# A change to a kernel

A Trainium2 kernel in raw Bass. Each change is traced through the code before it is run; then its result is given, and at the end why.

## The inputs

From the reference program:

~~~python
kernel_name = 'mk_flamingo_gated_d1_seqx_r8_32e749'
~~~

The reference program's inputs, by name, type and shape:

~~~text
x: float32 [16, 256, 128]
ctx_1024: float32 [16, 64, 128]
mask_1x1xSxS2_ik0: int32 [1, 1, 256, 64]
g_xattn: float32 [1]
g_ffn: float32 [1]
L0_xattn_wq: float32 [128, 128]
L0_xattn_bq: float32 [128]
L0_xattn_wk: float32 [128, 128]
L0_xattn_bk: float32 [128]
L0_xattn_wv: float32 [128, 128]
L0_xattn_bv: float32 [128]
L0_xattn_wo: float32 [128, 128]
L0_xattn_bo: float32 [128]
L0_ffn_router_w: float32 [128, 8]
L0_ffn_router_b: float32 [8]
L0_ffn_w1: float32 [8, 128, 1024]
L0_ffn_b1: float32 [8, 1024]
L0_ffn_w2: float32 [8, 512, 128]
L0_ffn_b2: float32 [8, 128]
~~~

## The kernel

This version passes the check below. Parts that the changes do not touch are left out, as marked.

~~~python
from contextlib import ExitStack
import concourse.bass as bass
from concourse import mybir
ALU = mybir.AluOpType
ACT = mybir.ActivationFunctionType
AX = mybir.AxisListType
F32 = mybir.dt.float32
F32R = mybir.dt.float32r
BF16 = mybir.dt.bfloat16
I32 = mybir.dt.int32
P = 128
MASKED = -(2.0 ** 100)
def need(eng, sem, value):
    if isinstance(value, int) and value <= 0:
        return
    eng.wait_ge(sem, value)
def gated_xattn_moe(nc, x, ctx_in, mask, g_xattn, g_ffn, wq, bq, wk, bk, wv, bv, wo, bo,
                    router_w, router_b, w1, b1, w2, b2, out):
    B, S, D = x.shape
    C = ctx_in.shape[1]
    H = 16
    DK = D // H
    E = router_w.shape[1]
    F2 = w1.shape[2]
    F = F2 // 2
    FB = F // P
    TB = S // P
    T = B * TB
    N = B * S
    G = 4
    HG = H // G
    SLOT = P // G
# ... lines 33 to 37 left out
    CT = T // CH
    FP = B // 2
    ROW = 2 * D + 8
    REGION = N + P
    FT = T + E - 1
    SPARE = FT - T
# ... lines 44 to 58 stand in the diff
    with ExitStack() as stack:
        def sb(name, shape, dt=F32):
            return stack.enter_context(nc.sbuf_tensor("sb_" + name, shape, dt))
        def sem(name):
            return stack.enter_context(nc.semaphore(name))
        ident = sb("ident", [P, P])
        identb = sb("identb", [P, P], BF16)
        before = sb("before", [P, P], BF16)
        ones_b = sb("ones_b", [P, P], BF16)
# ... lines 68 to 77 left out
        region0 = sb("region0", [P, E])
        region_int = sb("region_int", [P, E], I32)
        region_first = sb("region_first", [P, E])
# ... lines 81 to 96 left out
        tanh_g = sb("tanh_g", [P, 2])
        w_1 = sb("w_1", [P, E, F2])
# ... lines 99 to 102 left out
        xr = sb("xr", [P, T, ROW])
        ctx_sb = sb("ctx_sb", [P, B // 2, D])
        early = sb("early", [P, 4096])
        k4 = sb("k4", [P, B, HG, C])
# ... lines 107 to 117 left out
        qT = sb("qT", [P, B, S])
# ... lines 119 to 124 left out
        oT = sb("oT", [P, S])
        hold = sb("hold", [1, 1])
# ... lines 127 to 132 left out
        h2T = sb("h2T", [P, 2, S])
# ... lines 134 to 138 left out
        lbest = sb("lbest", [P, GT])
        onehot = sb("onehot", [P, T, E], BF16)
# ... lines 141 to 176 stand in the diff
        psB = [bank(f"B{g}") for g in range(G)]
        psO = bank("O")
        psY = bank("Y")
        psO16 = psO[:, :].bitcast(BF16)
        shift_parts = shift[:, :, :].rearrange("p t (g x) -> p t g x", g=G)
        tops = top[:, :, :, :].rearrange("p a t (g h) -> p a t g h", g=G)
        psY16 = psY[:, :].bitcast(BF16)
        ctx_sem, mask_sem, wk_sem, wv_sem, wqk_sem, w_in, w_big = (
            sem(n) for n in ("ctx_sem", "mask_sem", "wk_sem", "wv_sem", "wqk_sem", "w_in", "w_big"))
        x_in = [sem(f"x_in{c}") for c in range(CH)]
        const_pool, const_dve = sem("const_pool"), sem("const_dve")
        pads_in = sem("pads_in")
# ... lines 189 to 193 left out
        tanh_done, bv_ready, bo_psum, bo_sum, bo_ready, b1_turned, b1_ready, b2_ready = (
# ... lines 195 to 199 left out
        a_psum, a_max, shift_hi, shift_ready, shift_psum, sm_ready = (
            sem(n) for n in ("a_psum", "a_max", "shift_hi", "shift_ready", "shift_psum", "sm_ready"))
        b_psum, p_ready, pv_done, inv_ready, o_ready = (
            sem(n) for n in ("b_psum", "p_ready", "pv_done", "inv_ready", "o_ready"))
        wo_psum, xb_ready, x2_ready, st2_done, mv2_ready, rstd2_ready, h_ready = (
            sem(n) for n in ("wo_psum", "xb_ready", "x2_ready", "st2_done", "mv2_ready", "rstd2_ready", "h_ready"))
        sigmoid_set = sem("sigmoid_set")
# ... lines 207 to 214 stand in the diff
        fx_psum, fx_ready, w1_ready, g_psum, a_psum2, sig_ready, hid_ready, y_psum, res_ready = (
            sem(n) for n in ("fx_psum", "fx_ready", "w1_ready", "g_psum", "a_psum2", "sig_ready", "hid_ready", "y_psum",
                             "res_ready"))
        W_IN = 8 * 16
# ... lines 219 to 230 stand in the diff
        @block.sync
        def _(sp):
            sp.dma_start(ctx_sb[:, :, :], ctx_in.rearrange("(a b) k d -> (b k) a d", b=2)).then_inc(ctx_sem, 16)
            sp.dma_start(w_k[:, :], wk).then_inc(wk_sem, 16)
            xv = x.rearrange("b (t p) d -> p (b t) d", p=P)
            for c in range(CH):
                sp.dma_start(xr[:, c * CT:(c + 1) * CT, 0:D], xv[:, c * CT:(c + 1) * CT, :]).then_inc(x_in[c], 16)
# ... lines 238 to 248 left out
            for i in range(W_PARTS):
                n = E // W_PARTS
                sp.dma_start(w_1[:, i * n:(i + 1) * n, :],
                             w1.rearrange("e d f -> d e f")[:, i * n:(i + 1) * n, :]).then_inc(w_big, 16)
                sp.dma_start(w_2[:, i * n:(i + 1) * n, :, :],
                             w2.rearrange("e (k p) d -> p e k d", p=P)[:, i * n:(i + 1) * n, :, :])\
                    .then_inc(w_big, 16)
            sp.wait_ge(const_pool, CONSTANTS)
# ... lines 257 to 275 stand in the diff
            pool.memset(ident[:, :], 0.0).then_inc(const_pool, 1)
            pool.wait_ge(const_pool, 1)
            pool.affine_select(out=ident[:, :], in_=ident[:, :], compare_op=ALU.not_equal, fill=1.0,
                               base=0, pattern=[[-1, P]], channel_multiplier=1).then_inc(const_pool, 1)
            pool.memset(before[:, :], 1.0).then_inc(const_pool, 1)
            pool.memset(pad_rows[:, :], 0.0).then_inc(const_pool, 1)
            pool.wait_ge(const_pool, 4)
            pool.affine_select(out=before[:, :], in_=before[:, :], compare_op=ALU.is_gt, fill=0.0,
                               base=0, pattern=[[1, P]], channel_multiplier=-1).then_inc(const_pool, 1)
            pool.iota(pad_rows[:, 2 * D:2 * D + 1].bitcast(I32), [[0, 1]], base=NO_TOKEN,
                      channel_multiplier=1).then_inc(const_pool, 1)
            pool.memset(ones_b[:, :], 1.0).then_inc(const_pool, 1)
            pool.memset(zero_e[:, :], 0.0).then_inc(const_pool, 1)
# ... lines 289 to 298 stand in the diff
                t0, t1 = c * CT, (c + 1) * CT
                pool.wait_ge(stats_done, 2 * CT * (c + 1))
                need(pool, rstd_ready, 2 * c)
                pool.tensor_scalar(neg1[:, :], mv1[:, t0:t1, 0], -1.0, None, ALU.mult).then_inc(rstd_step, 1)
                pool.tensor_scalar(ve1[:, :], mv1[:, t0:t1, 1], EPS, None, ALU.add).then_inc(rstd_step, 1)
# ... lines 304 to 309 left out
            def add_bias(b):
                pool.wait_ge(bo_ready, 1)
                need(pool, t_psum, b // 2 + 1)
                pool.tensor_tensor(xr[:, b * TB:(b + 1) * TB, 0:D], xr[:, b * TB:(b + 1) * TB, 0:D],
                                   bo_g[:, None, :].to_broadcast([P, TB, D]), ALU.add).then_inc(xb_ready, 1)
            def scatter(t):
                b = t // TB
                pool.wait_ge(pos_ready, routed_by[b] + 1)
                pool.wait_ge(h_ready, t + 1)
# ... lines 319 to 325 stand in the diff
                need(pool, h_ready, TB * (b - 1))
                need(pool, rstd2_ready, 2 * b)
                pool.tensor_scalar(neg2[:, :], mv2[:, par, :, 0], -1.0, None, ALU.mult).then_inc(rstd2_step, 1)
                pool.tensor_scalar(ve2[:, :], mv2[:, par, :, 1], EPS, None, ALU.add).then_inc(rstd2_step, 1)
                pool.wait_ge(rstd2_step, 2 * b + 2)
# ... lines 331 to 358 stand in the diff
                e = pool.value_load(tile_expert[0:1, t:t + 1], min_val=0, max_val=E - 1)
                k = t % NR
                pool.wait_ge(row_in[k], 16 * (t // NR + 1))
                pool.tensor_tensor(fr[:, k, 0:D], fr[:, k, 0:D],
                                   b2_g[:, bass.ds(e, 1), :].rearrange("p o d -> p (o d)"), ALU.add).then_inc(res_ready, 1)
            def store(t):
                u, k = t // NR, t % NR
                pool.wait_ge(fo_ready[k], u + 1)
# ... lines 367 to 380 stand in the diff
        def _(act):
            act.dma_start(mask_i[:, :, :], mask.rearrange("a b (t p) c -> p (a b t) c", p=P)).then_inc(mask_sem, 16)
# ... lines 383 to 438 left out
            def exps(i):
                need(act, pv_done, i)
                for g in range(G):
                    act.wait_ge(b_psum, G * i + g + 1)
                    act.activation(pT[:, g, :, :].rearrange("p a s -> p (a s)"), psB[g][:, :], ACT.Exp, scale=SCALE)\
                        .then_inc(p_ready, 1)
            def norm2(b):
                par = b % 2
                act.wait_ge(rstd2_ready, 2 * b + 2)
                for k in range(TB):
                    t = TB * b + k
                    act.activation(xr[:, t, D:2 * D], xr[:, t, 0:D], ACT.Identity, bias=nmr2[:, par, k:k + 1],
                                   scale=rstd2[:, par, k:k + 1]).then_inc(h_ready, 1)
            def logits_out(b):
                act.wait_ge(lg_psum, b + 1)
                act.activation(lg_raw[:, TB * b:TB * (b + 1), :].rearrange("p t e -> p (t e)"), psB[0][:, 0:TB * E], ACT.Copy)\
                    .then_inc(lg_ready, 1)
# ... lines 456 to 467 stand in the diff
                    logits_out(i - 3)
                if has(i - 2):
                    turn2_out(i - 2)
                if has(i - 2) and logits_at[i - 2] == i:
                    logits_out(i - 2)
                if has(i - 1):
# ... lines 474 to 491 stand in the diff
                act.wait_ge(g_psum, t + 1)
                for f in range(FB):
# ... lines 494 to 506 stand in the diff
            dve.memset(v_one[:, :], 0.0).then_inc(v_zero, 1)
            dve.wait_ge(v_zero, 2)
# ... lines 509 to 597 left out
            dve.tensor_copy(b1T[:, :, :].rearrange("p e k -> p (e k)"), psB[0][:, 0:E * F2 // P])\
                .then_inc(b1_ready, 1)
            dve.wait_ge(bo_sum, 1)
            dve.wait_ge(tanh_done, 1)
            dve.tensor_scalar(bo_g[:, :], bo_g[:, :], tanh_g[:, 0:1], None, ALU.mult).then_inc(bo_ready, 1)
            queries(7)
            dve.wait_ge(const_pool, CONSTANTS)
# ... lines 605 to 613 stand in the diff
                dve.reciprocal(inv[:, :], psO[:, S:2 * S]).then_inc(inv_ready, 1)
                dve.wait_ge(inv_ready, b + 1)
                need(dve, wo_psum, b)
                dve.tensor_tensor(oT[:, :], psO[:, 0:S], inv[:, :], ALU.mult).then_inc(o_ready, 1)
# ... lines 618 to 621 left out
            def add_residual(b):
                dve.wait_ge(wo_psum, b + 1)
                dve.wait_ge(xb_ready, b + 1)
                dve.scalar_tensor_tensor(out=xr[:, TB * b:TB * (b + 1), 0:D],
                                         in0=psY[:, 0:S].rearrange("p (t d) -> p t d", d=D),
                                         scalar=tanh_g[:, 0:1], in1=xr[:, TB * b:TB * (b + 1), 0:D],
                                         op0=ALU.mult, op1=ALU.add).then_inc(x2_ready, 1)
            def statistics2(b):
                dve.wait_ge(x2_ready, b + 1)
                for k in range(TB):
                    dve.bn_stats(st2[:, k, :], xr[:, TB * b + k, 0:D]).then_inc(st2_done, 1)
            def moments2(b):
                dve.wait_ge(st2_done, TB * (b + 1))
                need(dve, rstd2_ready, 2 * (b - 1))
                for k in range(TB):
                    dve.bn_aggr(mv2[:, b % 2, k, :], st2[:, k, :]).then_inc(mv2_ready, 1)
# ... lines 638 to 649 left out
            def choose(n):
                b0, b_end = GROUPS[n]
                t0, t1 = b0 * TB, b_end * TB
                nt = t1 - t0
                r = 7 * n
                dve.wait_ge(lg_ready, b_end)
                dve.tensor_tensor(lg[:, 0:nt, :], lg_raw[:, t0:t1, :], b_r[:, None, :].to_broadcast([P, nt, E]), ALU.add)\
                    .then_inc(route_dve, 1)
                dve.wait_ge(route_dve, r + 1)
                dve.tensor_reduce(lmax[:, 0:nt], lg[:, 0:nt, :], AX.X, ALU.max).then_inc(route_dve, 1)
                dve.wait_ge(route_dve, r + 2)
                dve.tensor_tensor(leq[:, 0:nt, :], lg[:, 0:nt, :], lmax[:, 0:nt, None].to_broadcast([P, nt, E]),
                                  ALU.is_equal).then_inc(route_dve, 1)
                dve.wait_ge(route_dve, r + 3)
                dve.tensor_tensor(lrev[:, 0:nt, :], leq[:, 0:nt, :], rev_expert[:, None, :].to_broadcast([P, nt, E]),
                                  ALU.mult).then_inc(route_dve, 1)
                dve.wait_ge(route_dve, r + 4)
                dve.tensor_reduce(lbest[:, 0:nt], lrev[:, 0:nt, :], AX.X, ALU.max).then_inc(route_dve, 1)
                dve.wait_ge(route_dve, r + 5)
                dve.tensor_tensor(onehot[:, t0:t1, :], lrev[:, 0:nt, :], lbest[:, 0:nt, None].to_broadcast([P, nt, E]),
                                  ALU.is_equal).then_inc(onehot_ready, 1)
            def place(n):
                b0, b_end = GROUPS[n]
                t0, t1 = b0 * TB, b_end * TB
                nt = t1 - t0
# ... lines 675 to 690 stand in the diff
                    maximum(i + 1, 0)
                if has(i - 1):
                    add_residual(i - 1)
                    statistics2(i - 1)
                    moments2(i - 1)
# ... lines 696 to 698 left out
                if has(i + 1):
                    maximum(i + 1, 1)
                if has(i + 1):
                    shift_high(i + 1)
                    shift_low(i + 1)
# ... lines 704 to 734 stand in the diff
                e = dve.value_load(tile_expert[0:1, t:t + 1], min_val=0, max_val=E - 1)
                dve.wait_ge(a_psum2, t + 1)
                need(dve, y_psum, t - 1)
                for f in range(FB):
                    dve.wait_ge(sig_ready, FB * t + f + 1)
                    dve.scalar_tensor_tensor(
                        out=hid[:, k, f * P:(f + 1) * P], in0=up_bank(k)[:, f * P:(f + 1) * P],
                        scalar=b1T[:, bass.ds(e, 1), f:f + 1].rearrange("p o f -> p (o f)"),
                        in1=sig[:, k, f * P:(f + 1) * P], op0=ALU.add, op1=ALU.mult).then_inc(hid_ready, 1)
            def finish(t):
                k = t % NR
                dve.wait_ge(y_psum, t + 1)
                dve.wait_ge(res_ready, t + 1)
# ... lines 748 to 763 stand in the diff
            pe.wait_ge(ctx_sem, 16)
            for c in range(2):
                for k in range(4):
                    last = pe.transpose((psO, psY)[c][:, k * P:(k + 1) * P], ctx_sb[:, 4 * c + k, :], ident[:, :])
                last.then_inc(ctx_psum, 1)
            pe.wait_ge(wk_sem, 32)
            for c in range(2):
                pe.wait_ge((ctx_evac, ctx_evac1)[c], 1)
                last = pe.matmul(psA[:, c * 512:(c + 1) * 512], w_k[:, :], ctxT[:, 8 * c:8 * c + 8, 0, :],
# ... lines 773 to 776 left out
            for t in range(TB):
                last = pe.transpose(psO16[:, t * P:(t + 1) * P], mask_b[:, t, :, :].rearrange("p a k -> p (a k)"),
# ... lines 779 to 816 left out
            def maxima(b, t):
# ... lines 818 to 824 left out
                for hf in range(2):
                    r = slice(C * hf, C * hf + C)
                    last = pe.matmul(psA[:, hf * 512:(hf + 1) * 512], maskT[r, t * P:(t + 1) * P],
                                     identb[r, None, C * hf:C * hf + C].to_broadcast([C, H2, C]), start=False, stop=True,
                                     tile_position=(C * hf, 0))
                last.then_inc(a_psum, 1)
            def scores(b):
                need(pe, p_ready, G * b)
                need(pe, lg_ready, b - 3)
                need(pe, t2_evac, b - 2)
                need(pe, region_ready, sum(at < b for at in place_at))
                if b == 0:
                    pe.wait_ge(bo_sum, 1)
                    pe.wait_ge(b1_ready, 1)
# ... lines 839 to 851 left out
            def subtract_maxima(b):
                pe.wait_ge(sm_ready, b + 1)
                for k in range(2):
                    for g in range(G):
                        r = slice(SLOT * g, SLOT * g + SLOT)
                        last = pe.matmul(psB[g][:, k * S:(k + 1) * S], shift_cols[r, k, :], sm[r, b % 2, :], start=False,
# ... lines 858 to 860 left out
            def values(b, c):
                pe.wait_ge(p_ready, G * (b + 1))
                need(pe, o_ready, b)
                for k in range(2):
                    for g in range(G):
                        c0 = 32 - 32 * k
                        kept = (v_st[:, b, g, c0:c0 + 32], v_one[:, c0:c0 + 32])[c]
                        last = pe.matmul(psO[SLOT * g:SLOT * g + SLOT, c * S:(c + 1) * S], kept, pT[:, g, k, :],
                                         start=(k == 0), stop=(k == 1), tile_position=(0, SLOT * g))
                return last
# ... lines 871 to 888 stand in the diff
                last.then_inc(lg_psum, 1)
            def ranks(n):
                b0, b_end = GROUPS[n]
                t0, t1 = b0 * TB, b_end * TB
                nt = t1 - t0
# ... lines 894 to 904 stand in the diff
            def shifts(b):
                pe.wait_ge(shift_ready, b + 1)
                need(pe, x2_ready, b - 1)
                for t in range(TB):
                    last = pe.transpose(psY16[:, t * P:(t + 1) * P], shift[:, t, :], identb[:, :])
                last.then_inc(shift_psum, 1)
# ... lines 911 to 921 stand in the diff
                    output(i - 1)
                if has(i - 3) and logits_at[i - 3] == i:
                    logits(i - 3)
                if has(i - 2):
                    turn2(i - 2)
# ... lines 927 to 931 left out
                if has(i):
                    values(i, 1)
                    values(i, 0).then_inc(pv_done, 1)
                if has(i - 2) and logits_at[i - 2] == i:
                    logits(i - 2)
                if has(i + 1):
                    scores(i + 1)
                    masks(i + 1)
# ... lines 940 to 957 stand in the diff
                        last = pe.matmul((up_bank, gate_bank)[c](k)[:, f * P:(f + 1) * P], w_1s[:, k, o:o + P], fxT[:, k, :], start=True, stop=True)
                    last.then_inc(done, 1)
# ... lines 960 to 966 stand in the diff
                                     w_2[:, bass.ds(e, 1), f:f + 1, :], start=(f == 0), stop=(f == FB - 1))
                last.then_inc(y_psum, 1)
            turn(0)
# ... lines 970 to 979 stand in the diff
        'L0_ffn_router_b', 'L0_ffn_w1', 'L0_ffn_b1', 'L0_ffn_w2', 'L0_ffn_b2']
# ... lines 981 to 996 left out
~~~

## The check

Each version is built for the chip and then run in the instruction-level simulator with its race detector on. The run must end, and the outputs must be finite and agree with the reference within bounds. A version can fail by a data race, a semaphore race, a deadlock, NaN or inf, wrong values, a read of memory that it has not written, or a refusal by the build. The simulator fills memory that was never written with NaN and refuses most reads of bytes that still belong to an earlier tile. The race detector takes semaphore waits and drains, with what follows from them, as order. Queue order serves between TensorE's matmuls and transposes, except in the row-tile case below; on another engine it does not order a compute instruction's write after an earlier compute instruction's read, whatever the distance. It also counts as data races, when nothing orders them, two engines on one PSUM bank and 32-partition quadrant, reads included; two matmuls from different row tiles of one tiling mode into one bank and quadrant; and two Pool instructions in which different Q7 cores both read or both write the same 16 partitions, the cores being counted from each operand's start partition. A wait on an engine's compute instruction covers its earlier compute instructions. Most reads of SBUF or PSUM bytes last written under another tensor's name are refused, padding included.

## Change 1, to the kernel above

~~~diff
--- before.py
+++ after.py
@@ -44,15 +44,21 @@
     ROWS = E * REGION + SPARE * P
     NO_TOKEN = 2 * N
     GT = 4 * TB
-    GROUPS = [(0, 3), (3, 6), (6, 9), (9, 11), (11, 12), (12, 14), (14, 15), (15, 16)]
+    GROUPS = [(0, 3), (3, 6), (6, 9), (9, 11), (11, 13), (13, 16)]
+    LAST_GROUP = len(GROUPS) - 1
+    EARLY = 3
+    ET = GROUPS[EARLY][1] * TB
+    T1 = (ET * P - E * (P - 1)) // P
+    T2 = FT - T1
     routed_by = {}
     for n, (b0, b1_) in enumerate(GROUPS):
         for b in range(b0, b1_):
             routed_by[b] = n
-    LATE = B - 3
+    LATE = B - 4
     logits_at = {b: b + (3 if b < LATE else 2) for b in range(B)}
     choose_at = [logits_at[b_end - 1] for b0, b_end in GROUPS]
     place_at = [n + 1 for n in choose_at]
+    choose_at[LAST_GROUP] = place_at[LAST_GROUP] = B + 9
     routed = nc.dram_tensor("routed_rows", (ROWS, ROW), F32, kind="Internal").ap()
     pad_block = routed[E * REGION:E * REGION + P, :].rearrange("(a b) r -> a (b r)", a=16)
     out_rows = out.rearrange("b s d -> (b s) d")
@@ -141,36 +147,36 @@
         slot = sb("slot", [P, GT, E])
         slot1 = sb("slot1", [P, GT, E])
         pos = sb("pos", [P, T], I32)
-        count = sb("count", [1, E])
-        ntile = sb("ntile", [1, E])
-        cum = sb("cum", [1, E])
         zero_e = sb("zero_e", [1, E])
-        jump = sb("jump", [1, E])
-        e_sum = sb("e_sum", [1, FT])
-        r_sum = sb("r_sum", [1, FT])
         tile_expert = sb("tile_expert", [1, FT], I32)
         tile_row = sb("tile_row", [1, FT], I32)
         pad_i = sb("pad_i", [1, E], I32)
-        NR = 6
+        NR = T1
         ctxT = early[:, 0:2048].rearrange("p (b r c) -> p b r c", b=B, r=2)
         xh = early[:, 2048:3072].rearrange("p (j t d) -> p j t d", j=2, d=D)
         turned = early[:, 3072:4096].rearrange("p (j s) -> p j s", j=2)
         w_1s = early[:, 0:2 * F2].rearrange("p (k f) -> p k f", k=2)
-        fr = early[:, 2048:2048 + NR * ROW].rearrange("p (k r) -> p k r", k=NR)
+        fxT = early[:, 2048:2048 + 2 * P].rearrange("p (k s) -> p k s", k=2)
+        fo = early[:, 2304:2304 + NR * D].rearrange("p (k d) -> p k d", k=NR)
+        fr = k4[:, :, :, :].rearrange("p b h c -> p (b h c)")[:, 0:NR * ROW].rearrange("p (k r) -> p k r", k=NR)
+        q_flat = qT[:, :, :].rearrange("p b s -> p (b s)")
+        sig = q_flat[:, 0:2 * F].rearrange("p (k f) -> p k f", k=2)
+        hid = q_flat[:, 2 * F:4 * F].rearrange("p (k f) -> p k f", k=2)
+        table = q_flat[0:1, 2048:2816]
+        past = table[:, 0:T2 * E].rearrange("p (t e) -> p t e", e=E)
+        jumps = table[:, 256:256 + T2 * E].rearrange("p (t e) -> p t e", e=E)
+        count, part, full, cum, jump, cum2, jump2, step_e = (
+            table[:, 512 + 8 * k:520 + 8 * k] for k in range(8))
+        count_i = count.bitcast(I32)
+        taken = table[:, 580:580 + E + 1]
+        r_sum = table[:, 600:600 + T2]
+        e_sum = table[:, 640:640 + T2]
         pT_flat = pT[:, :, :, :].rearrange("p q a s -> p q (a s)")
         pT_all = pT[:, :, :, :].rearrange("p q a s -> p (q a s)")
         kT = pT_all[:, 0:B * C].rearrange("p (b c) -> p b c", c=C)
-        tile_i = pT_all[0:1, 1536:1536 + FT * E].bitcast(I32).rearrange("p (t e) -> p t e", e=E)
-        steps_i = oT[0:1, 0:E * T].bitcast(I32).rearrange("p (e t) -> p e t", t=T)
+        tile_i = pT_all[0:1, 1536:1536 + T2 * E].bitcast(I32).rearrange("p (t e) -> p t e", e=E)
         ctx_flat = ctx_sb[:, :, :].rearrange("p a d -> p (a d)")
-        steps_f = ctx_flat[0:1, 0:E * T].rearrange("p (e t) -> p e t", t=T)
-        tile_f = ctx_flat[0:1, 256:256 + FT * E].rearrange("p (t e) -> p t e", e=E)
-        over = early[0:1, 0:E * T].rearrange("p (e t) -> p e t", t=T)
-        past = early[0:1, 256:256 + FT * E].rearrange("p (t e) -> p t e", e=E)
-        jumps = early[0:1, 768:768 + FT * E].rearrange("p (t e) -> p t e", e=E)
-        fxT = h2T[:, :, 0:P]
-        sig, hid = pT_flat[:, 0:2, :], pT_flat[:, 2:4, :]
-        fo = ctx_sb[:, 0:NR, :]
+        tile_0 = ctx_flat[0:1, 0:T2 * E].rearrange("p (t e) -> p t e", e=E)
         def bank(name, n=1):
             return stack.enter_context(nc.psum_tensor("ps_" + name, [P, n * 512], F32))
         psA = bank("A", 2)
@@ -207,8 +213,9 @@
         t2_psum, t2_evac, lg_psum, lg_ready = (sem(n) for n in ("t2_psum", "t2_evac", "lg_psum", "lg_ready"))
         route_dve, onehot_ready, rank_psum, rank_read, region_ready, pos_ready, scattered = (
             sem(n) for n in ("route_dve", "onehot_ready", "rank_psum", "rank_read", "region_ready", "pos_ready", "scattered"))
-        table_dve, table_ready, pad_ready, padded = (
-            sem(n) for n in ("table_dve", "table_ready", "pad_ready", "padded"))
+        table_dve, table1_ready, table_ready, pad_ready, padded = (
+            sem(n) for n in ("table_dve", "table1_ready", "table_ready", "pad_ready", "padded"))
+        scattered1, w1_act = sem("scattered1"), sem("w1_act")
         row_in = [sem(f"row_in{k}") for k in range(NR)]
         stored = [sem(f"stored{k}") for k in range(NR)]
         fo_ready = [sem(f"fo_ready{k}") for k in range(NR)]
@@ -219,12 +226,16 @@
         W_PARTS = 4
         W_BIG = (2 * W_PARTS + 1) * 16
         IDENT = 2
-        CONSTANTS = 15
+        CONSTANTS = 14
         FIRST, LAST = -2, B + 3
         def up_bank(k):
-            return (psA[:, 0:512], psB[0][:, :])[k]
+            return (psA[:, 0:512], psB[3][:, :])[k]
         def gate_bank(k):
-            return (psA[:, 512:1024], psB[1][:, :])[k]
+            return (psA[:, 512:1024], psB[2][:, :])[k]
+        def turn2_bank(b):
+            return psB[1] if b < B - 2 else psB[0]
+        def rank_bank(n):
+            return psB[2] if n < LAST_GROUP else psB[0]
         def has(b):
             return 0 <= b < B
         block = stack.enter_context(nc.Block())
@@ -257,19 +268,24 @@
             for k in range(SPARE):
                 r0 = E * REGION + k * P
                 sp.dma_start(routed[r0:r0 + P, :], pad_rows[:, :]).then_inc(pads_in, 16)
-            sp.wait_ge(pads_in, 16 * SPARE)
-            sp.wait_ge(pad_ready, 1)
-            for e in range(E // 2):
-                r = sp.value_load(pad_i[0:1, e:e + 1], min_val=0, max_val=ROWS - P)
-                sp.dma_start(routed[bass.ds(r, P), :].rearrange("(a b) r -> a (b r)", a=16), pad_block).then_inc(padded, 16)
-            sp.wait_ge(scattered, 16 * T)
-            sp.wait_ge(padded, 16 * E)
-            sp.wait_ge(table_ready, 2)
             def fetch(u, k):
                 need(sp, stored[k], 16 * u)
                 r = sp.value_load(tile_row[0:1, bass.ds(NR * u + k, 1)], min_val=0, max_val=ROWS - P)
                 sp.dma_start(fr[:, k, :], routed[bass.ds(r, P), :]).then_inc(row_in[k], 16)
-            for t in range(FT):
+            sp.wait_ge(shift_psum, B)
+            sp.wait_ge(scattered1, 16 * ET)
+            sp.wait_ge(table1_ready, 2)
+            for t in range(T1):
+                fetch(0, t)
+            sp.wait_ge(pads_in, 16 * SPARE)
+            sp.wait_ge(pad_ready, 1)
+            for e in range(E):
+                r = sp.value_load(pad_i[0:1, e:e + 1], min_val=0, max_val=ROWS - P)
+                sp.dma_start(routed[bass.ds(r, P), :].rearrange("(a b) r -> a (b r)", a=16), pad_block).then_inc(padded, 16)
+            sp.wait_ge(scattered, 16 * (T - ET))
+            sp.wait_ge(padded, 16 * E)
+            sp.wait_ge(table_ready, 2)
+            for t in range(T1, FT):
                 fetch(t // NR, t % NR)
         @block.gpsimd
         def _(pool):
@@ -289,10 +305,9 @@
             pool.memset(minus_half[:, :], -0.5).then_inc(const_pool, 1)
             pool.iota(rev_int[:, :], [[-1, E]], base=E, channel_multiplier=0).then_inc(const_pool, 1)
             pool.iota(region_int[:, :], [[REGION, E]], base=0, channel_multiplier=0).then_inc(const_pool, 1)
-            pool.iota(steps_i[:, :, :], [[0, E], [P, T]], base=0, channel_multiplier=0).then_inc(const_pool, 1)
-            pool.iota(tile_i[:, :, :], [[1, FT], [0, E]], base=0, channel_multiplier=0).then_inc(const_pool, 1)
+            pool.iota(tile_i[:, :, :], [[P, T2], [0, E]], base=0, channel_multiplier=0).then_inc(const_pool, 1)
             pool.memset(xr[:, :, 2 * D:], 0.0).then_inc(const_pool, 1)
-            pool.wait_ge(const_pool, 14)
+            pool.wait_ge(const_pool, 13)
             pool.iota(xr[:, :, 2 * D:2 * D + 1].bitcast(I32), [[P, T], [0, 1]], base=0,
                       channel_multiplier=1).then_inc(const_pool, 1)
             def rstd(c):
@@ -319,7 +334,8 @@
                 pool.wait_ge(const_pool, CONSTANTS)
                 pool.indirect_dma_start(
                     routed[:, :], bass.IndirectOffsetOnAxis(ap=pos[:, t:t + 1], axis=0),
-                    xr[:, t, :], None, bounds_check=ROWS - 1, oob_is_err=True).then_inc(scattered, 16)
+                    xr[:, t, :], None, bounds_check=ROWS - 1, oob_is_err=True)\
+                    .then_inc(scattered1 if t < ET else scattered, 16)
             def rstd_2(b):
                 par = b % 2
                 pool.wait_ge(mv2_ready, TB * (b + 1))
@@ -331,28 +347,30 @@
                 pool.tensor_tensor(rstd2[:, par, :], ve2[:, :], minus_half[:, 0:TB], ALU.pow).then_inc(rstd2_ready, 1)
                 pool.wait_ge(rstd2_ready, 2 * b + 1)
                 pool.tensor_tensor(nmr2[:, par, :], neg2[:, :], rstd2[:, par, :], ALU.mult).then_inc(rstd2_ready, 1)
-            ready, sent = 0, 0
-            add_bias(0)
-            for i in range(1, LAST):
-                if has(i - 1):
-                    rstd_2(i - 1)
+            ready, sent, biased = 0, 0, 0
+            while biased < 2:
+                add_bias(biased)
+                biased += 1
+            for i in range(1, B):
+                rstd_2(i - 1)
                 for n, (b0, b_end) in enumerate(GROUPS):
-                    if place_at[n] == i:
+                    if place_at[n] == i and n <= EARLY:
                         ready = b_end * TB
-                room = 3 if i < B else T
+                room = 3
                 while sent < ready and room:
                     scatter(sent)
                     sent += 1
                     room -= 1
-                if has(i):
-                    add_bias(i)
-                if i == 2:
+                while biased < min(3 * i + 3, B):
+                    add_bias(biased)
+                    biased += 1
+                if i == 6:
                     pool.wait_ge(w_big, W_BIG)
                     pool.wait_ge(tanh_done, 1)
                     pool.tensor_scalar(b2_g[:, :, :].rearrange("p e d -> p (e d)"),
                                        b2_g[:, :, :].rearrange("p e d -> p (e d)"), tanh_g[:, 1:2], None, ALU.mult)\
                         .then_inc(b2_ready, 1)
-            while sent < T:
+            while sent < ready:
                 scatter(sent)
                 sent += 1
             def residual(t):
@@ -367,14 +385,30 @@
                 pool.indirect_dma_start(
                     out_rows, bass.IndirectOffsetOnAxis(ap=fr[:, k, 2 * D:2 * D + 1].bitcast(I32), axis=0),
                     fo[:, k, :], None, bounds_check=N - 1, oob_is_err=False).then_inc(stored[k], 16)
-            pool.wait_ge(table_ready, 2)
+            pool.wait_ge(table1_ready, 2)
             pool.wait_ge(b2_ready, 1)
             residual(0)
             residual(1)
+            scatter(ET)
+            scatter(ET + 1)
+            rstd_2(B - 1)
             for t in range(FT):
+                if t + 2 == T1:
+                    pool.wait_ge(table_ready, 2)
                 if t + 2 < FT:
                     residual(t + 2)
-                store(t)
+                if t == 0:
+                    scatter(ET + 2)
+                    scatter(ET + 3)
+                elif 6 <= t < 9:
+                    scatter(ET + 4 + 2 * (t - 6))
+                    scatter(ET + 5 + 2 * (t - 6))
+                elif 9 <= t < 12:
+                    store(2 * t - 13)
+                    store(2 * t - 12)
+                else:
+                    store(t - 1)
+            store(FT - 1)
             for k in range(NR):
                 pool.wait_ge(stored[k], 16 * ((FT + NR - 1 - k) // NR))
         @block.scalar
@@ -456,12 +490,12 @@
             def turn2_out(b):
                 act.wait_ge(t2_psum, b + 1)
                 need(act, lg_psum, b - 1)
-                act.activation(h2T[:, b % 2, :], psB[1][:, 0:S], ACT.Copy).then_inc(t2_evac, 1)
+                act.activation(h2T[:, b % 2, :], turn2_bank(b)[:, 0:S], ACT.Copy).then_inc(t2_evac, 1)
             def shifts(b):
                 act.wait_ge(shift_psum, b + 1)
                 need(act, b_psum, G * (b - 1))
                 act.activation(sm[:, b % 2, :], psY16[:, 0:S], ACT.Copy).then_inc(sm_ready, 1)
-            for i in range(FIRST, LAST):
+            for i in range(FIRST, B - 1):
                 if has(i):
                     exps(i)
                 if has(i - 3) and logits_at[i - 3] == i:
@@ -474,18 +508,17 @@
                     norm2(i - 1)
                 if has(i + 1):
                     shifts(i + 1)
-                if i == B - 1:
-                    act.activation(hold[:, :], tanh_g[0:1, 0:1], ACT.Sigmoid).then_inc(sigmoid_set, 1)
-            act.wait_ge(pads_in, 16 * SPARE)
-            act.wait_ge(pad_ready, 1)
-            for e in range(E // 2, E):
-                r = act.value_load(pad_i[0:1, e:e + 1], min_val=0, max_val=ROWS - P)
-                act.dma_start(routed[bass.ds(r, P), :].rearrange("(a b) r -> a (b r)", a=16), pad_block).then_inc(padded, 16)
+            def weights(t):
+                k = t % 2
+                e = act.value_load(tile_expert[0:1, t:t + 1], min_val=0, max_val=E - 1)
+                need(act, a_psum2, t - 1)
+                act.activation(w_1s[:, k, 0:F], w_1[:, bass.ds(e, 1), 0:F].rearrange("p o f -> p (o f)"), ACT.Copy)\
+                    .then_inc(w1_act, 1)
             def rows(t):
                 k = t % 2
                 act.wait_ge(fx_psum, t + 1)
                 need(act, a_psum2, t - 1)
-                act.activation(fxT[:, k, :], psB[2 + k][:, 0:P], ACT.Copy).then_inc(fx_ready, 1)
+                act.activation(fxT[:, k, :], psB[1][:, 0:P], ACT.Copy).then_inc(fx_ready, 1)
             def gates_of(t):
                 k = t % 2
                 e = act.value_load(tile_expert[0:1, t:t + 1], min_val=0, max_val=E - 1)
@@ -494,13 +527,38 @@
                     act.activation(sig[:, k, f * P:(f + 1) * P], gate_bank(k)[:, f * P:(f + 1) * P], ACT.Sigmoid,
                                    bias=b1T[:, bass.ds(e, 1), FB + f:FB + f + 1].rearrange("p o f -> p (o f)"))\
                         .then_inc(sig_ready, 1)
-            act.wait_ge(table_ready, 2)
+            exps(B - 1)
+            turn2_out(B - 3)
+            act.wait_ge(w_big, W_BIG)
+            act.wait_ge(table1_ready, 2)
+            weights(0)
+            logits_out(B - 3)
+            act.activation(hold[:, :], tanh_g[0:1, 0:1], ACT.Sigmoid).then_inc(sigmoid_set, 1)
             rows(0)
+            weights(1)
             rows(1)
+            norm2(B - 2)
+            act.wait_ge(b1_ready, 1)
+            gates_of(0)
             for t in range(FT):
-                gates_of(t)
+                if t + 2 < T1:
+                    weights(t + 2)
+                if t == 1:
+                    norm2(B - 1)
+                if t + 1 == T1:
+                    act.wait_ge(table_ready, 2)
+                if t + 1 < FT:
+                    gates_of(t + 1)
                 if t + 2 < FT:
                     rows(t + 2)
+                if t == 0:
+                    turn2_out(B - 2)
+                if t == 1:
+                    logits_out(B - 2)
+                if t == 2:
+                    turn2_out(B - 1)
+                if t == 3:
+                    logits_out(B - 1)
         @block.vector
         def _(dve):
             dve.memset(v_st[:, :, :, :], 0.0).then_inc(v_zero, 1)
@@ -605,9 +663,8 @@
             dve.tensor_copy(rev_expert[:, :], rev_int[:, :]).then_inc(const_dve, 1)
             dve.tensor_copy(region0[:, :], region_int[:, :]).then_inc(const_dve, 1)
             dve.tensor_copy(region_first[:, :], region_int[:, :]).then_inc(const_dve, 1)
-            dve.tensor_copy(steps_f[:, :, :], steps_i[:, :, :]).then_inc(const_dve, 1)
-            dve.tensor_copy(tile_f[:, :, :], tile_i[:, :, :]).then_inc(const_dve, 1)
-            dve.wait_ge(const_dve, 13)
+            dve.tensor_copy(tile_0[:, :, :], tile_i[:, :, :]).then_inc(const_dve, 1)
+            dve.wait_ge(const_dve, 12)
             def invert(b):
                 dve.wait_ge(pv_done, b + 1)
                 need(dve, o_ready, b)
@@ -675,16 +732,16 @@
                 r = 7 * n
                 dve.wait_ge(rank_psum, n + 1)
                 need(dve, region_ready, n)
-                dve.tensor_tensor(slot[:, 0:nt, :], psB[2][:, 0:nt * E].rearrange("p (t e) -> p t e", e=E),
+                dve.tensor_tensor(slot[:, 0:nt, :], rank_bank(n)[:, 0:nt * E].rearrange("p (t e) -> p t e", e=E),
                                   region0[:, None, :].to_broadcast([P, nt, E]), ALU.add).then_inc(route_dve, 1)
                 dve.wait_ge(route_dve, r + 6)
-                dve.tensor_tensor(region0[:, :], psB[2][:, nt * E:(nt + 1) * E], region0[:, :], ALU.add)\
+                dve.tensor_tensor(region0[:, :], rank_bank(n)[:, nt * E:(nt + 1) * E], region0[:, :], ALU.add)\
                     .then_inc(region_ready, 1)
                 dve.tensor_tensor(slot1[:, 0:nt, :], slot[:, 0:nt, :], onehot[:, t0:t1, :], ALU.mult).then_inc(route_dve, 1)
                 dve.wait_ge(route_dve, r + 7)
                 with nc.allow_low_precision(reason="row numbers: integers below 2**24"):
                     dve.tensor_reduce(pos[:, t0:t1], slot1[:, 0:nt, :], AX.X, ALU.add).then_inc(pos_ready, 1)
-            for i in range(FIRST, LAST + 2):
+            for i in range(FIRST, B - 1):
                 if has(i - 1):
                     invert(i - 1)
                 if has(i + 1):
@@ -704,31 +761,53 @@
                 for n, (b0, b_end) in enumerate(GROUPS):
                     if choose_at[n] == i:
                         choose(n)
-            dve.wait_ge(region_ready, len(GROUPS))
             chain = [0]
             def link(ins):
                 chain[0] += 1
                 ins.then_inc(table_dve, 1)
                 dve.wait_ge(table_dve, chain[0])
-            dve.tensor_copy(pad_i[:, :], region0[0:1, :]).then_inc(pad_ready, 1)
-            link(dve.tensor_tensor(count[:, :], region0[0:1, :], region_first[0:1, :], ALU.subtract))
-            link(dve.tensor_tensor(over[:, :, :], count[:, :, None].to_broadcast([1, E, T]), steps_f[:, :, :], ALU.is_gt))
-            link(dve.tensor_reduce(ntile[:, :], over[:, :, :], AX.X, ALU.add))
-            link(dve.tensor_tensor_scan(cum[:, :], ntile[:, :], zero_e[:, :], 0.0, ALU.add, ALU.add))
-            link(dve.tensor_scalar(jump[:, :], ntile[:, :], -float(P), float(REGION), ALU.mult, ALU.add))
-            link(dve.tensor_tensor(past[:, :, :], tile_f[:, :, :], cum[:, None, :].to_broadcast([1, FT, E]), ALU.is_ge))
-            link(dve.tensor_tensor(jumps[:, :, :], past[:, :, :], jump[:, None, :].to_broadcast([1, FT, E]), ALU.mult))
-            link(dve.tensor_reduce(e_sum[:, :], past[:, :, :], AX.X, ALU.add))
-            link(dve.tensor_reduce(r_sum[:, :], jumps[:, :, :], AX.X, ALU.add))
-            dve.tensor_scalar(tile_expert[:, :], e_sum[:, :], float(E - 1), None, ALU.min).then_inc(table_ready, 1)
-            dve.scalar_tensor_tensor(out=tile_row[:, :], in0=tile_f[:, :, 0], scalar=float(P), in1=r_sum[:, :],
-                                     op0=ALU.mult, op1=ALU.add).then_inc(table_ready, 1)
-            dve.wait_ge(table_ready, 2)
+            def first_table():
+                link(dve.tensor_tensor(count_i, region0[0:1, :], region_first[0:1, :], ALU.subtract))
+                link(dve.tensor_scalar(count_i, count_i, -P, None, ALU.bitwise_and))
+                link(dve.tensor_copy(full, count_i))
+                link(dve.tensor_tensor_scan(cum, full, zero_e[:, :], 0.0, ALU.add, ALU.add))
+                link(dve.tensor_scalar(jump, full, -1.0, float(REGION), ALU.mult, ALU.add))
+                link(dve.tensor_tensor(past[:, 0:T1, :], tile_0[:, 0:T1, :], cum[:, None, :].to_broadcast([1, T1, E]), ALU.is_ge))
+                link(dve.tensor_tensor(jumps[:, 0:T1, :], past[:, 0:T1, :], jump[:, None, :].to_broadcast([1, T1, E]), ALU.mult))
+                with nc.allow_low_precision(reason="expert numbers: integers below 8"):
+                    dve.tensor_reduce(tile_expert[:, 0:T1], past[:, 0:T1, :], AX.X, ALU.add).then_inc(table1_ready, 1)
+                link(dve.tensor_reduce(r_sum[:, 0:T1], jumps[:, 0:T1, :], AX.X, ALU.add))
+                dve.tensor_tensor(tile_row[:, 0:T1], tile_0[:, 0:T1, 0], r_sum[:, 0:T1], ALU.add).then_inc(table1_ready, 1)
+            def tiles_taken():
+                link(dve.tensor_tensor(part, full, cum, ALU.subtract))
+                link(dve.tensor_scalar(part, part, float(T1 * P), 0.0, ALU.add, ALU.max))
+                dve.memset(taken[:, E:E + 1], 0.0).then_inc(table_dve, 1)
+                chain[0] += 1
+                link(dve.tensor_tensor(taken[:, 0:E], part, full, ALU.min))
+                link(dve.tensor_tensor(step_e, taken[:, 1:E + 1], taken[:, 0:E], ALU.subtract))
+                link(dve.tensor_scalar(step_e, step_e, float(REGION), None, ALU.add))
+            def tiles_left():
+                link(dve.scalar_tensor_tensor(out=count_i, in0=region0[0:1, :], scalar=float(P - 1), in1=region_first[0:1, :],
+                                              op0=ALU.add, op1=ALU.subtract))
+                link(dve.tensor_scalar(count_i, count_i, -P, None, ALU.bitwise_and))
+                link(dve.tensor_tensor(full, count_i, taken[:, 0:E], ALU.subtract))
+                link(dve.tensor_tensor_scan(cum2, full, zero_e[:, :], 0.0, ALU.add, ALU.add))
+                link(dve.tensor_tensor(jump2, step_e, full, ALU.subtract))
+            def second_table():
+                link(dve.tensor_tensor(past[:, :, :], tile_0[:, :, :], cum2[:, None, :].to_broadcast([1, T2, E]), ALU.is_ge))
+                link(dve.tensor_tensor(jumps[:, :, :], past[:, :, :], jump2[:, None, :].to_broadcast([1, T2, E]), ALU.mult))
+                link(dve.tensor_reduce(e_sum, past[:, :, :], AX.X, ALU.add))
+            def second_rows():
+                link(dve.tensor_reduce(r_sum, jumps[:, :, :], AX.X, ALU.add))
+                dve.tensor_scalar(tile_expert[:, T1:FT], e_sum, float(E - 1), None, ALU.min).then_inc(table_ready, 1)
+                dve.scalar_tensor_tensor(out=tile_row[:, T1:FT], in0=r_sum, scalar=taken[:, 0:1], in1=tile_0[:, :, 0],
+                                         op0=ALU.add, op1=ALU.add).then_inc(table_ready, 1)
             def weights(t):
                 k = t % 2
+                f0 = F if t < T1 else 0
                 e = dve.value_load(tile_expert[0:1, t:t + 1], min_val=0, max_val=E - 1)
                 need(dve, a_psum2, t - 1)
-                dve.tensor_copy(w_1s[:, k, :], w_1[:, bass.ds(e, 1), :].rearrange("p o f -> p (o f)"))\
+                dve.tensor_copy(w_1s[:, k, f0:], w_1[:, bass.ds(e, 1), f0:].rearrange("p o f -> p (o f)"))\
                     .then_inc(w1_ready, 1)
             def gate(t):
                 k = t % 2
@@ -748,16 +827,43 @@
                 need(dve, stored[k], 16 * (t // NR))
                 dve.scalar_tensor_tensor(out=fo[:, k, :], in0=(psO, psY)[t % 2][:, 0:D], scalar=tanh_g[:, 1:2],
                                          in1=fr[:, k, 0:D], op0=ALU.mult, op1=ALU.add).then_inc(fo_ready[k], 1)
+            invert(B - 2)
+            first_table()
+            dve.wait_ge(table1_ready, 2)
             dve.wait_ge(w_big, W_BIG)
             weights(0)
             weights(1)
+            add_residual(B - 2)
+            statistics2(B - 2)
+            moments2(B - 2)
+            place(LAST_GROUP - 1)
+            invert(B - 1)
             gate(0)
             for t in range(FT):
+                if t == 0:
+                    add_residual(B - 1)
+                    statistics2(B - 1)
+                    moments2(B - 1)
                 if t + 2 < FT:
                     weights(t + 2)
                 if t + 1 < FT:
                     gate(t + 1)
                 finish(t)
+                if t == 2:
+                    tiles_taken()
+                if t == 4:
+                    choose(LAST_GROUP)
+                if t == 5:
+                    place(LAST_GROUP)
+                    dve.wait_ge(region_ready, LAST_GROUP + 1)
+                    dve.tensor_copy(pad_i[:, :], region0[0:1, :]).then_inc(pad_ready, 1)
+                if t == 6:
+                    tiles_left()
+                if t == 7:
+                    second_table()
+                if t == 8:
+                    second_rows()
+                    dve.wait_ge(table_ready, 2)
         @block.tensor
         def _(pe):
             pe.wait_ge(const_pool, IDENT)
@@ -871,18 +977,22 @@
             def output(b):
                 pe.wait_ge(o_ready, b + 1)
                 need(pe, sm_ready, min(b + 2, B))
+                if b == B - 1:
+                    pe.wait_ge(x2_ready, b)
                 for t in range(TB):
                     last = pe.matmul(psY[:, t * D:(t + 1) * D], oT[:, t * P:(t + 1) * P], w_o[:, :], start=True, stop=True)
                 last.then_inc(wo_psum, 1)
             def turn2(b):
                 pe.wait_ge(h_ready, TB * (b + 1))
                 need(pe, p_ready, min(G * (b + 2) + 2, G * B))
+                if b >= B - 2:
+                    pe.wait_ge(lg_ready, b)
                 for k in range(TB):
-                    last = pe.transpose(psB[1][:, k * P:(k + 1) * P], xr[:, TB * b + k, D:2 * D], ident[:, :])
+                    last = pe.transpose(turn2_bank(b)[:, k * P:(k + 1) * P], xr[:, TB * b + k, D:2 * D], ident[:, :])
                 last.then_inc(t2_psum, 1)
             def logits(b):
                 pe.wait_ge(t2_evac, b + 1)
-                need(pe, p_ready, min(G * (b + 3) + 1, G * B))
+                need(pe, p_ready, min(G * logits_at[b] + 1, G * B))
                 for k in range(TB):
                     last = pe.matmul(psB[0][:, k * E:(k + 1) * E], h2T[:, b % 2, k * P:(k + 1) * P], w_r[:, :],
                                      start=True, stop=True)
@@ -894,11 +1004,13 @@
                 pe.wait_ge(onehot_ready, n + 1)
                 need(pe, region_ready, n)
                 need(pe, p_ready, min(G * place_at[n] + 3, G * B))
-                pe.matmul(psB[2][:, 0:nt * E], before[:, :], onehot[:, t0:t1, :], start=True, stop=False,
+                if n == LAST_GROUP:
+                    pe.wait_ge(lg_ready, B)
+                pe.matmul(rank_bank(n)[:, 0:nt * E], before[:, :], onehot[:, t0:t1, :], start=True, stop=False,
                           skip_group_check=True)
                 for k in range(nt):
                     w = nt - k
-                    last = pe.matmul(psB[2][:, (k + 1) * E:(nt + 1) * E], ones_b[:, :],
+                    last = pe.matmul(rank_bank(n)[:, (k + 1) * E:(nt + 1) * E], ones_b[:, :],
                                      onehot[:, t0 + k:t0 + k + 1, :].to_broadcast([P, w, E]), start=False, stop=(k == nt - 1),
                                      skip_group_check=True)
                 last.then_inc(rank_psum, 1)
@@ -911,11 +1023,11 @@
             pe.wait_ge(mask_evac, 1)
             pe.wait_ge(k4_ready, HG)
             pe.wait_ge(k8_ready, H2)
-            pe.wait_ge(const_dve, 13)
+            pe.wait_ge(const_dve, 12)
             pe.wait_ge(const_pool, CONSTANTS)
             pe.wait_ge(q_ready, FP)
             pe.wait_ge(t_evac, FP)
-            for i in range(FIRST, LAST + 2):
+            for i in range(FIRST, B):
                 if has(i):
                     subtract_maxima(i)
                 if has(i - 1):
@@ -940,18 +1052,25 @@
                     shifts(i + 1)
                 if has(i + 2):
                     maxima(i + 2, 0)
-            pe.wait_ge(table_ready, 2)
+            pe.wait_ge(table1_ready, 2)
             pe.wait_ge(w_big, W_BIG)
             def turn(t):
-                j, k = t % NR, t % 2
+                j = t % NR
                 pe.wait_ge(row_in[j], 16 * (t // NR + 1))
-                need(pe, fx_ready, t - 1)
-                pe.transpose(psB[2 + k][:, 0:P], fr[:, j, D:2 * D], ident[:, :]).then_inc(fx_psum, 1)
+                need(pe, fx_ready, t)
+                if t == 0:
+                    pe.wait_ge(t2_evac, B - 2)
+                pe.transpose(psB[1][:, 0:P], fr[:, j, D:2 * D], ident[:, :]).then_inc(fx_psum, 1)
             def up(t):
                 k = t % 2
                 pe.wait_ge(fx_ready, t + 1)
                 pe.wait_ge(w1_ready, t + 1)
+                pe.wait_ge(w1_act, min(t + 1, T1))
                 need(pe, hid_ready, FB * (t - 1))
+                if t == 0:
+                    pe.wait_ge(a_max, TB * B)
+                if t == 1:
+                    pe.wait_ge(region_ready, LAST_GROUP)
                 for c, done in ((1, g_psum), (0, a_psum2)):
                     for f in range(FB):
                         o = c * F + f * P
@@ -960,7 +1079,12 @@
             def down(t):
                 k = t % 2
                 e = pe.value_load(tile_expert[0:1, t:t + 1], min_val=0, max_val=E - 1)
-                need(pe, fo_ready[(t - 2) % NR], (t - 2) // NR + 1)
+                if t == 0:
+                    pe.wait_ge(o_ready, B)
+                if t == 1:
+                    pe.wait_ge(x2_ready, B)
+                if t >= 2:
+                    pe.wait_ge(fo_ready[(t - 2) % NR], (t - 2) // NR + 1)
                 for f in range(FB):
                     pe.wait_ge(hid_ready, FB * t + f + 1)
                     last = pe.matmul((psO, psY)[k][:, 0:D], hid[:, k, f * P:(f + 1) * P],
@@ -970,10 +1094,24 @@
             turn(1)
             up(0)
             for t in range(FT):
+                if t == 0:
+                    output(B - 1)
                 if t + 1 < FT:
                     up(t + 1)
                 if t + 2 < FT:
                     turn(t + 2)
+                if t == 0:
+                    turn2(B - 2)
+                if t == 1:
+                    logits(B - 2)
+                if t == 2:
+                    turn2(B - 1)
+                if t == 3:
+                    logits(B - 1)
+                if t == 5:
+                    ranks(LAST_GROUP)
+                if t == T1:
+                    pe.wait_ge(table_ready, 2)
                 down(t)
 _INS = ['x', 'ctx_1024', 'mask_1x1xSxS2_ik0', 'g_xattn', 'g_ffn', 'L0_xattn_wq', 'L0_xattn_bq', 'L0_xattn_wk',
         'L0_xattn_bk', 'L0_xattn_wv', 'L0_xattn_bv', 'L0_xattn_wo', 'L0_xattn_bo', 'L0_ffn_router_w',
~~~

### Trace

1. The diff, hunk by hunk.
- Constants: six `GROUPS`; new `EARLY`, `ET`, `T1`, `T2`; `LATE = B - 4`; the last group leaves the main loops.
- Buffers: `NR = T1`; `fxT` and `fo` move into `early`, `fr` into `k4`; `sig`, `hid` and `table` move into `qT`; `count_i` is an I32 view of `count`.
- New semaphores `table1_ready`, `scattered1`, `w1_act`.
- `CONSTANTS = 14`; slot 1 of up/gate moves to `psB[3]`/`psB[2]`; new `turn2_bank`, `rank_bank`.
- SP: early fetches, then all pad DMAs, then late fetches.
- Pool: one iota fewer; `add_bias` runs ahead; scatters and stores are interleaved.
- ACT: shorter loop, new `weights`, `rows` reads `psB[1]`.
- DVE: `const_dve` 12, two tables, the tail of attention moved into the expert loop.
- PE: new waits in `output`, `turn2`, `ranks`, `turn`, `up`, `down`.

2. Numbers. `GROUPS` ends at 16, so B = 16. `psO[:, S:2 * S]` and the 256-wide `turned` rows give S = 256, TB = 2, T = 32; D = 128. The 8-wide table views give E = 8. FT = 39, ET = 22, T1 = (2816 − 1016)//128 = 14, T2 = 25, ROW = 264. `ctxT` gives C = 64.
- `fo` ends at 2304 + 1792 = 4096, the size of `early`.
- `fr` needs 3696 of the 4096 columns of `k4`.
- `past` takes 200 of 256 columns, `taken` is 580..589, `e_sum` ends at 665 of 768.
- `table` is 2048..2816 in `q_flat`; `w_1s` must end by column 2048 of `early`, so F ≤ 512 and `hid` ends by 2048. All views fit.

3. Constant counts. Pool increments: seven in the printed block, one on a line left out, `minus_half`, three iotas and the memset make 13, and the last iota makes 14. Both new constants agree. `const_dve` loses one copy, 13 to 12.

4. New DVE operands. `count_i` is written through the I32 view before each read. `tensor_tensor` converting fp32 to I32 is exact for counts below 4096. For `bitwise_and` with the immediate `-P`, the Trainium skill, "DVE: scalar operands, raw-bit mode, write accounting and state across instructions", says immediates are raw 32-bit patterns in that mode; how the builder encodes `-P` is not printed. The I32 `tensor_reduce` into `tile_expert` sits inside `allow_low_precision`. `tensor_tensor_scan(cum, full, ...)` is fp32 throughout. `taken[:, E]` is memset before `step_e` reads it, and the next `link` counts it through `chain[0] += 1`.

5. Do the early tiles stay within full tiles? 2816 tokens leave at most 127 × 8 in partial tiles, so the full rows are a multiple of 128 not below 1800, at least 1920. Tiles 0..13 start at most at 1664, below `cum[7]`, so `tile_expert` ≤ 7.

6. Which `region0` does `first_table` read? `logits_at` gives `choose_at` = 5, 8, 11, 13, 14 and `place_at` = 6, 9, 12, 14, 15. The DVE loop ends at i = 14, with groups 0..3 placed, which matches ET. The last write is `region0 ... .then_inc(region_ready, 1)` in `place(3)`. The old `dve.wait_ge(region_ready, len(GROUPS))` is removed. In `place`, `slot1` follows that write and `dve.wait_ge(route_dve, r + 7)` waits on it; a wait on a compute instruction covers the engine's earlier compute instructions, so the read is ordered. `route_dve` itself: the position of `place` against `choose` in the loop is left out.

7. `table` overwrites `qT` of batches 8..10. DVE has passed `pv_done` 15 in `invert(14)`, which follows every PE read of those batches. `sig` and `hid` cover at most batches 0..7 and are written later still.

8. `fr` over `k4`. SP waits `shift_psum` 16; `shifts(15)` follows `scores(15)` on PE. PE reads of `k4` come before `shift_psum` 16. The DMA then writes `fr` under the same tensor name.

9. Pool stores. t = 0 stores nothing; t = 1..5 store 0..4; t = 6..8 scatter tiles 26..31; t = 9..11 store 5..10; t = 12..38 store 11..37; then 38. Scatters of 22..25 come earlier, ten in all, matching `16 * (T - ET)`. `scatter(22)` needs `pos_ready` 5, given by `place(4)` before `gate(0)`. That needs `ranks(4)` at PE i = 15, inside the loop.

10. Tail order for a cycle. ACT `norm2(14)` needs `rstd_2(14)` (Pool i = 15), after DVE `moments2(14)`, which needs `output(14)` at PE i = 15; that needs `invert(14)`, issued first. ACT `rows(0)` and `rows(1)` come earlier and need the fetch, hence `scattered1` 352. Pool sends tiles 18..20 at i = 14, and 21 at i = 15 only after `rstd_2(14)`. DVE reaches `moments2(14)` after `weights(0)`, `weights(1)`, which wait on nothing from the fetch. The chain resolves. At t = 12 Pool waits `table_ready` (DVE t = 8). `residual(14)` needs fetch(1, 0), after `stored[0]` (t = 1) and `scattered` (t = 8), both already issued. PE loads `tile_expert[14]` in `down(14)` after its wait at `t == T1`.

11. `psB[1]`. `turn(0)` waits `t2_evac` 14; each later turn waits `fx_ready` t, the read of the previous one. One writer and one reader alternate.

12. `psB[0]`. `turn2(14)` waits `lg_ready` 14, `logits(14)` waits `t2_evac` 15, `turn2(15)` waits `lg_ready` 15, `ranks(5)` waits `lg_ready` 16. `logits(12)` is written at PE i = 14 after `p_ready` 57, and `scores(15)` then waits only `need(pe, lg_ready, b - 3)` = 12, which covers `logits_out(0..11)`.

13. Does `scores(15)` then meet `logits_out(12)`? PE i = 14: `logits(i - 2)` with `logits_at[12] == 14`, then directly `scores(i + 1)`, whose bank the `exps` read as `psB[g]`, g = 0 included. Before the change LATE = 13: batch 12 ran at i = 15, and the first early batch, 13, ran at i = 15 with no `scores` after it. Now `logits(12)` writes `psB[0][:, 0:16]` and `scores(15)` writes `psB[0]` next. Its other waits: `p_ready` 60 is `exps(14)`, which ACT issues before `logits_out(12)`. `t2_evac` 13 is `turn2_out(12)`, also before it. `region_ready` 4 is `place(3)`, which depends on `choose(3)` and, of `lg_ready`, on 11 only. `logits_out(12)` waits `lg_psum` 13 and gives `lg_ready` 13, which no printed wait of `scores(15)` demands. The body of `scores` is left out, but it is unchanged, and the old schedule never needed 13 there. The ACT read and the PE write share bank and quadrants unordered; the Trainium skill, "PSUM — Partial Sum Buffer", names that pairing a collision.

14. Remaining banks. `up(1)` writes `psB[2]` after `region_ready` 5, and `up(0)` waits `a_max` 32. `output(15)` waits `x2_ready` 15, `down(0)` waits `o_ready` 16, `down(1)` waits `x2_ready` 16. For t < T1, ACT and DVE write disjoint halves of `w_1s`.

15. Weighing. No printed operand is certain to be refused; the `-P` immediate is the open build risk. No cycle was found. The unordered pair on `psB[0]` in step 13 exists on every schedule and comes at i = 14, before any tail code runs. The forecast is a data race.

Verdict before the run: it fails with a data race (chance of passing: 14 in 100).

### Result

The version failed with a data race.

~~~text
PsumBankConflict: PSUM bank conflict (core 0): Activation READ(ps_B0) and the earlier PE WRITE(ps_B0) both use PSUM bank 2, partitions 0-31, and nothing orders them: the earlier instruction is PE instruction #943 and engine Activation is only synchronized with PE instructions through #934.
Prior Instruction I-8946 :  PE Matmult out=[dt.float32@ps_B0_set:[[512, 128], [1, 256]]] in=[dt.bfloat16@sb_maskT_set:[[256, 64], [1, 256]], dt.bfloat16@sb_key_cols_set:[[128, 64], [1, 128]]] start_tensor_calc=False stop_tensor_calc=False tile_size=(64, 128) tile_position=(0, 0) 
Current Instruction I-2435 : ACT Activation wait:S[lg_psum]>=13 out=[dt.float32@sb_lg_raw_set+192:[[256, 128], [1, 16]]] in=[dt.float32@ps_B0_set:[[512, 128], [1, 16]], 0, 1, 0] func=ActivationFunctionType.Copy  update:S[lg_ready]++1
~~~

## Trying a fix

Step 13 found this: the wait for `lg_psum` 13 marks the ACT read of `ps_B0` as `logits_out(12)`, synchronized with PE through #934; write #943 comes later, likely in `masks(15)`. `scores(15)` must first wait for `lg_ready` 13, counting every batch whose `logits_at` precedes `b`.

~~~diff
--- before.py
+++ after.py
@@ -937,5 +937,5 @@
             def scores(b):
                 need(pe, p_ready, G * b)
-                need(pe, lg_ready, b - 3)
+                need(pe, lg_ready, sum(at < b for at in logits_at.values()))
                 need(pe, t2_evac, b - 2)
                 need(pe, region_ready, sum(at < b for at in place_at))
~~~

The sum equals `b - 3` from batch 3 to 14 and is 13 for `scores(15)`, so its writes and those queued after it follow the read. ACT reaches `logits_out(12)` after `exps(14)` and `turn2_out(12)`, which need only PE work issued before `scores(15)`, so no cycle arises. The risk left is a second fault in the long tail, never reached by the first run, or the `-P` immediate; the printed counts there agree. Chance of passing: 73 in 100.

The patched version passed the check.

The run confirms that the extra wait closes the reported pair and that nothing behind it in the tail fails this check; it was not run on a chip. The patch cures the fault: at b = 15 the count becomes 13 and PE waits for the ACT read itself. It gives up only the overlap of `scores(15)`, and of what is queued after it on PE, with that read. Placing write #943 in `masks(15)` rests on left-out lines. No second place to mend shows.

## Why change 1 failed

The rule comes from the check: two engines on one PSUM bank and quadrant need an ordering wait. In the passing kernel `LATE = B - 3` put batch 12 at i = 15, so 12 logits preceded `scores(15)` and `b - 3` was exact.

A chip can meet the fault too (not run): the Trainium skill, "PSUM — Partial Sum Buffer", says colliding reads return wrong data. Even without overlap, a late read takes overwritten logits.

The trace in hindsight. Step 13 decided it, with 12 against 13 on `lg_ready`. It rested on the unprinted body of `scores`. The call of `place` is not printed either, but `choose` ends the DVE loop body, so `place(3)` comes before `choose(4)`; step 6 left that order open, and `region_ready` 4 does not order the pair. Steps 6, 8 and 9 rested on left-out loop lines.

Step 3 is false in "seven in the printed block, one on a line left out": eight increments are printed there, and the totals 13 and 14 hold. Step 2 is false in "the 256-wide `turned` rows": `early[:, 3072:4096]` split with j=2 gives rows of 512. S = 256 still holds, as the 256-element rows of `maskT` in the message show.

The first run already showed that the build accepts the `-P` immediate, which settles the build doubt of steps 4 and 15. The patched version's pass bears out its value.

To carry over. When a schedule constant such as `LATE` moves a producer to an earlier trip, recompute every fixed-offset wait like `b - 3` that guards reuse of what it writes, a PSUM bank or any other buffer, at the trips around the new boundary, including lines the diff leaves untouched.
